# DLRM tower: new standing/moving split per block, a new column order for the moving sums in the `zb` ring, a scheduler rule tied to that ring, and retuned plan constants

A Trainium2 kernel in raw Bass, reviewed for correctness before it was run.

## The reference

~~~python
import numpy as np
import jax
import jax.numpy as jnp
def _softmax(x, axis=-1):
    return jax.nn.softmax(x, axis=axis)
def _gelu(x):
    return jax.nn.gelu(x, approximate=True)
def _silu(x):
    return jax.nn.silu(x)
def _sigmoid(x):
    return jax.nn.sigmoid(x)
def _layernorm(x, axis=-1, eps=1e-05):
    m = jnp.mean(x, axis=axis, keepdims=True)
    v = jnp.var(x, axis=axis, keepdims=True)
    return (x - m) / jnp.sqrt(v + eps)
def _scatter_add(tgt, idx, src, axis=0):
    return tgt.at[idx].add(src)
def _segment_sum(src, seg, n):
    return jax.ops.segment_sum(src, seg, n)
kernel_name = 'mk_dlrm_tower_d1_rec_r8_758a94'
def setup_inputs(seed: int=0):
    np.random.seed(seed)
    _w = jnp.asarray
    def _rec_inputs():
        import jax
        import jax.numpy as jnp
        _tk = jax.random.key(seed)
        dense_ctx = jax.random.normal(jax.random.fold_in(_tk, 190), (2048, 16), jnp.float32)
        ids = jnp.stack([jax.random.randint(jax.random.fold_in(_tk, 200 + f), (2048,), 0, v, jnp.int32) for f, v in enumerate([1000, 1250, 1000, 12500, 12500, 1000, 1000, 1000, 12500, 12500, 1000, 125000, 1250, 125000, 1000, 1250, 1250, 1250, 125000, 12500, 1000, 12500, 1250, 1000, 1000, 12500, 1000, 1000, 1000, 12500, 1000, 1000, 1000, 1000, 1000, 1000, 1000, 1250, 1250, 1000])], axis=1)
        tbl_0 = 0.05 * jax.random.normal(jax.random.fold_in(_tk, 500 + 0), (1000, 64), jnp.float32)
        tbl_1 = 0.05 * jax.random.normal(jax.random.fold_in(_tk, 500 + 1), (1250, 64), jnp.float32)
        tbl_2 = 0.05 * jax.random.normal(jax.random.fold_in(_tk, 500 + 2), (1000, 64), jnp.float32)
        tbl_3 = 0.05 * jax.random.normal(jax.random.fold_in(_tk, 500 + 3), (12500, 64), jnp.float32)
        tbl_4 = 0.05 * jax.random.normal(jax.random.fold_in(_tk, 500 + 4), (12500, 64), jnp.float32)
        tbl_5 = 0.05 * jax.random.normal(jax.random.fold_in(_tk, 500 + 5), (1000, 64), jnp.float32)
        tbl_6 = 0.05 * jax.random.normal(jax.random.fold_in(_tk, 500 + 6), (1000, 64), jnp.float32)
        tbl_7 = 0.05 * jax.random.normal(jax.random.fold_in(_tk, 500 + 7), (1000, 64), jnp.float32)
        tbl_8 = 0.05 * jax.random.normal(jax.random.fold_in(_tk, 500 + 8), (12500, 64), jnp.float32)
        tbl_9 = 0.05 * jax.random.normal(jax.random.fold_in(_tk, 500 + 9), (12500, 64), jnp.float32)
        tbl_10 = 0.05 * jax.random.normal(jax.random.fold_in(_tk, 500 + 10), (1000, 64), jnp.float32)
        tbl_11 = 0.05 * jax.random.normal(jax.random.fold_in(_tk, 500 + 11), (125000, 64), jnp.float32)
        tbl_12 = 0.05 * jax.random.normal(jax.random.fold_in(_tk, 500 + 12), (1250, 64), jnp.float32)
        tbl_13 = 0.05 * jax.random.normal(jax.random.fold_in(_tk, 500 + 13), (125000, 64), jnp.float32)
        tbl_14 = 0.05 * jax.random.normal(jax.random.fold_in(_tk, 500 + 14), (1000, 64), jnp.float32)
        tbl_15 = 0.05 * jax.random.normal(jax.random.fold_in(_tk, 500 + 15), (1250, 64), jnp.float32)
        tbl_16 = 0.05 * jax.random.normal(jax.random.fold_in(_tk, 500 + 16), (1250, 64), jnp.float32)
        tbl_17 = 0.05 * jax.random.normal(jax.random.fold_in(_tk, 500 + 17), (1250, 64), jnp.float32)
        tbl_18 = 0.05 * jax.random.normal(jax.random.fold_in(_tk, 500 + 18), (125000, 64), jnp.float32)
        tbl_19 = 0.05 * jax.random.normal(jax.random.fold_in(_tk, 500 + 19), (12500, 64), jnp.float32)
        tbl_20 = 0.05 * jax.random.normal(jax.random.fold_in(_tk, 500 + 20), (1000, 64), jnp.float32)
        tbl_21 = 0.05 * jax.random.normal(jax.random.fold_in(_tk, 500 + 21), (12500, 64), jnp.float32)
        tbl_22 = 0.05 * jax.random.normal(jax.random.fold_in(_tk, 500 + 22), (1250, 64), jnp.float32)
        tbl_23 = 0.05 * jax.random.normal(jax.random.fold_in(_tk, 500 + 23), (1000, 64), jnp.float32)
        tbl_24 = 0.05 * jax.random.normal(jax.random.fold_in(_tk, 500 + 24), (1000, 64), jnp.float32)
        tbl_25 = 0.05 * jax.random.normal(jax.random.fold_in(_tk, 500 + 25), (12500, 64), jnp.float32)
        tbl_26 = 0.05 * jax.random.normal(jax.random.fold_in(_tk, 500 + 26), (1000, 64), jnp.float32)
        tbl_27 = 0.05 * jax.random.normal(jax.random.fold_in(_tk, 500 + 27), (1000, 64), jnp.float32)
        tbl_28 = 0.05 * jax.random.normal(jax.random.fold_in(_tk, 500 + 28), (1000, 64), jnp.float32)
        tbl_29 = 0.05 * jax.random.normal(jax.random.fold_in(_tk, 500 + 29), (12500, 64), jnp.float32)
        tbl_30 = 0.05 * jax.random.normal(jax.random.fold_in(_tk, 500 + 30), (1000, 64), jnp.float32)
        tbl_31 = 0.05 * jax.random.normal(jax.random.fold_in(_tk, 500 + 31), (1000, 64), jnp.float32)
        tbl_32 = 0.05 * jax.random.normal(jax.random.fold_in(_tk, 500 + 32), (1000, 64), jnp.float32)
        tbl_33 = 0.05 * jax.random.normal(jax.random.fold_in(_tk, 500 + 33), (1000, 64), jnp.float32)
        tbl_34 = 0.05 * jax.random.normal(jax.random.fold_in(_tk, 500 + 34), (1000, 64), jnp.float32)
        tbl_35 = 0.05 * jax.random.normal(jax.random.fold_in(_tk, 500 + 35), (1000, 64), jnp.float32)
        tbl_36 = 0.05 * jax.random.normal(jax.random.fold_in(_tk, 500 + 36), (1000, 64), jnp.float32)
        tbl_37 = 0.05 * jax.random.normal(jax.random.fold_in(_tk, 500 + 37), (1250, 64), jnp.float32)
        tbl_38 = 0.05 * jax.random.normal(jax.random.fold_in(_tk, 500 + 38), (1250, 64), jnp.float32)
        tbl_39 = 0.05 * jax.random.normal(jax.random.fold_in(_tk, 500 + 39), (1000, 64), jnp.float32)
        _rk = jax.random.fold_in(_tk, 7)
        W_top1 = 0.0354441 * jax.random.normal(jax.random.fold_in(_tk, 801), (796, 512), jnp.float32)
        W_top2 = 0.0441942 * jax.random.normal(jax.random.fold_in(_tk, 802), (512, 256), jnp.float32)
        W_top3 = 0.0625 * jax.random.normal(jax.random.fold_in(_tk, 803), (256, 1), jnp.float32)
        b_top1 = jnp.zeros((512,), jnp.float32)
        b_top2 = jnp.zeros((256,), jnp.float32)
        return (dense_ctx, ids, tbl_0, tbl_1, tbl_2, tbl_3, tbl_4, tbl_5, tbl_6, tbl_7, tbl_8, tbl_9, tbl_10, tbl_11, tbl_12, tbl_13, tbl_14, tbl_15, tbl_16, tbl_17, tbl_18, tbl_19, tbl_20, tbl_21, tbl_22, tbl_23, tbl_24, tbl_25, tbl_26, tbl_27, tbl_28, tbl_29, tbl_30, tbl_31, tbl_32, tbl_33, tbl_34, tbl_35, tbl_36, tbl_37, tbl_38, tbl_39, W_top1, b_top1, W_top2, b_top2, W_top3)
    dense_ctx, ids, tbl_0, tbl_1, tbl_2, tbl_3, tbl_4, tbl_5, tbl_6, tbl_7, tbl_8, tbl_9, tbl_10, tbl_11, tbl_12, tbl_13, tbl_14, tbl_15, tbl_16, tbl_17, tbl_18, tbl_19, tbl_20, tbl_21, tbl_22, tbl_23, tbl_24, tbl_25, tbl_26, tbl_27, tbl_28, tbl_29, tbl_30, tbl_31, tbl_32, tbl_33, tbl_34, tbl_35, tbl_36, tbl_37, tbl_38, tbl_39, W_top1, b_top1, W_top2, b_top2, W_top3 = _rec_inputs()
    def _L0_rec_setup():
        import jax, jax.numpy as jnp
        import numpy as np
        def _pair_indices(num_fields):
            i_idx, j_idx = np.triu_indices(num_fields, k=1)
            return (jnp.asarray(i_idx), jnp.asarray(j_idx))
        key = jax.random.key(seed)
        k1, k2 = jax.random.split(key)
        B, F, D = (256, 40, 64)
        P = F * (F - 1) // 2
        x = jax.random.normal(k1, (B, F, D), dtype=jnp.float32)
        W = jax.random.normal(k2, (P, D, D), dtype=jnp.float32) * (1.0 / np.sqrt(D))
        return {'x': x, 'W': W}
    _L0_rec_all = _L0_rec_setup()
    _L0_rec_in = {k: v for k, v in _L0_rec_all.items() if k in ('W',)}
    del _L0_rec_all
    return {'dense_ctx': dense_ctx, 'ids': ids, 'tbl_0': tbl_0, 'tbl_1': tbl_1, 'tbl_2': tbl_2, 'tbl_3': tbl_3, 'tbl_4': tbl_4, 'tbl_5': tbl_5, 'tbl_6': tbl_6, 'tbl_7': tbl_7, 'tbl_8': tbl_8, 'tbl_9': tbl_9, 'tbl_10': tbl_10, 'tbl_11': tbl_11, 'tbl_12': tbl_12, 'tbl_13': tbl_13, 'tbl_14': tbl_14, 'tbl_15': tbl_15, 'tbl_16': tbl_16, 'tbl_17': tbl_17, 'tbl_18': tbl_18, 'tbl_19': tbl_19, 'tbl_20': tbl_20, 'tbl_21': tbl_21, 'tbl_22': tbl_22, 'tbl_23': tbl_23, 'tbl_24': tbl_24, 'tbl_25': tbl_25, 'tbl_26': tbl_26, 'tbl_27': tbl_27, 'tbl_28': tbl_28, 'tbl_29': tbl_29, 'tbl_30': tbl_30, 'tbl_31': tbl_31, 'tbl_32': tbl_32, 'tbl_33': tbl_33, 'tbl_34': tbl_34, 'tbl_35': tbl_35, 'tbl_36': tbl_36, 'tbl_37': tbl_37, 'tbl_38': tbl_38, 'tbl_39': tbl_39, 'W_top1': W_top1, 'b_top1': b_top1, 'W_top2': W_top2, 'b_top2': b_top2, 'W_top3': W_top3, 'L0_rec_W': _L0_rec_in['W']}
def reference(dense_ctx, ids, tbl_0, tbl_1, tbl_2, tbl_3, tbl_4, tbl_5, tbl_6, tbl_7, tbl_8, tbl_9, tbl_10, tbl_11, tbl_12, tbl_13, tbl_14, tbl_15, tbl_16, tbl_17, tbl_18, tbl_19, tbl_20, tbl_21, tbl_22, tbl_23, tbl_24, tbl_25, tbl_26, tbl_27, tbl_28, tbl_29, tbl_30, tbl_31, tbl_32, tbl_33, tbl_34, tbl_35, tbl_36, tbl_37, tbl_38, tbl_39, W_top1, b_top1, W_top2, b_top2, W_top3, L0_rec_W):
    import jax
    import jax.numpy as jnp
    def _L0_rec_ref(x, W):
        import jax, jax.numpy as jnp
        import numpy as np
        def _pair_indices(num_fields):
            i_idx, j_idx = np.triu_indices(num_fields, k=1)
            return (jnp.asarray(i_idx), jnp.asarray(j_idx))
        B, F, D = x.shape
        i_idx, j_idx = _pair_indices(F)
        vi = x[:, i_idx, :]
        vj = x[:, j_idx, :]
        viW = jnp.einsum('bpd,pde->bpe', vi, W)
        out = jnp.einsum('bpe,bpe->bp', viW, vj)
        return out
    e = jnp.stack([tbl_0[ids[:, 0]], tbl_1[ids[:, 1]], tbl_2[ids[:, 2]], tbl_3[ids[:, 3]], tbl_4[ids[:, 4]], tbl_5[ids[:, 5]], tbl_6[ids[:, 6]], tbl_7[ids[:, 7]], tbl_8[ids[:, 8]], tbl_9[ids[:, 9]], tbl_10[ids[:, 10]], tbl_11[ids[:, 11]], tbl_12[ids[:, 12]], tbl_13[ids[:, 13]], tbl_14[ids[:, 14]], tbl_15[ids[:, 15]], tbl_16[ids[:, 16]], tbl_17[ids[:, 17]], tbl_18[ids[:, 18]], tbl_19[ids[:, 19]], tbl_20[ids[:, 20]], tbl_21[ids[:, 21]], tbl_22[ids[:, 22]], tbl_23[ids[:, 23]], tbl_24[ids[:, 24]], tbl_25[ids[:, 25]], tbl_26[ids[:, 26]], tbl_27[ids[:, 27]], tbl_28[ids[:, 28]], tbl_29[ids[:, 29]], tbl_30[ids[:, 30]], tbl_31[ids[:, 31]], tbl_32[ids[:, 32]], tbl_33[ids[:, 33]], tbl_34[ids[:, 34]], tbl_35[ids[:, 35]], tbl_36[ids[:, 36]], tbl_37[ids[:, 37]], tbl_38[ids[:, 38]], tbl_39[ids[:, 39]]], axis=1)
    z = _L0_rec_ref(e, L0_rec_W)
    z = z.reshape(z.shape[0], -1)
    h = jnp.concatenate([z, dense_ctx], axis=1)
    h = jnp.maximum(h @ W_top1 + b_top1, 0.0)
    h = jnp.maximum(h @ W_top2 + b_top2, 0.0)
    y = h @ W_top3
    return y
_drawn_inputs = setup_inputs
def setup_inputs(seed=0):
    import zlib
    import numpy as np
    out = dict(_drawn_inputs(seed))
    spreads = {'b_top1': (0.0, 0.1), 'b_top2': (0.0, 0.1)}
    factors = {}
    for name, (base, spread) in spreads.items():
        noise = np.random.default_rng([zlib.crc32(name.encode()), seed]).standard_normal(out[name].shape)
        drawn = base * np.exp(spread * noise) if base else spread * noise
        out[name] = jnp.asarray(drawn.astype(out[name].dtype))
    for name, factor in factors.items():
        out[name] = (out[name] * factor).astype(out[name].dtype)
    return out
~~~

## The kernel before

This version passed the check below.

Parts that the change does not touch are left out, as marked.

~~~python
from contextlib import ExitStack
import concourse.bass as bass
import numpy as np
from concourse import mybir
ALU = mybir.AluOpType
ACT = mybir.ActivationFunctionType
AX = mybir.AxisListType
F32 = mybir.dt.float32
I32 = mybir.dt.int32
P = 128
FIELDS, DIM = 40, 64
DUOS = FIELDS // 2
QUADS = DUOS // 4
BLOCK = 512
SUBS = BLOCK // P
NB = 4
H1, H2 = 512, 256
M1, M2 = H1 // P, H2 // P
MOVED = [(0, 4, 3, 4, 6), (0, 4, 5, 5, 12), (0, 4, 5, 5, 12), (0, 4, 5, 5, 12)]
FOLD = 2 * 8
HALF = 2
X_SLOTS = 24
ROW_SLOTS = 12
WF_SLOTS, WR_SLOTS, WI_SLOTS = 4, 2, 2
U_SLOTS = 3
FPROD_SLOTS = 9
RPROD_SLOTS = {'V': 2, 'A': 3, 'P': 2}
HOT = 4
HOT_PARTS = 125
HOT_LOADS = [slice(0, 112), slice(112, 125)]
HOT_FIELDS = [2 * (DUOS - 1 - n) + par for n in range(HOT) for par in range(2)]
TABLE_ROWS = {32: 1000, 33: 1000, 34: 1000, 35: 1000, 36: 1000, 37: 1250, 38: 1250, 39: 1000}
HOT_SPLIT = [TABLE_ROWS[f] // HOT_PARTS for f in HOT_FIELDS]
HOT_AT = [DIM * sum(HOT_SPLIT[:i]) for i in range(len(HOT_SPLIT) + 1)]
HOT_STEPS = [(2 * n + par, c) for n in range(HOT) for c in range(max(HOT_SPLIT[2 * n:2 * n + 2]))
             for par in range(2) if c < HOT_SPLIT[2 * n + par]]
HOT_END = [max(i for i, (h, _) in enumerate(HOT_STEPS) if h // 2 == n) + 1 for n in range(HOT)]
HOT_SLOTS = 14
Z_TILES = 64
STRIPS = 4
Z_HALVES = Z_TILES // (2 * HALF)
DENSE = 16
class Shape:
    def __init__(self, moved):
        self.moved = moved
        self.standing = [("F", n, k) for n in range(DUOS) for k in range(moved[n // 4], n)]
        self.chunks = [(q, k) for q in range(QUADS) for k in range(moved[q])]
        self.moving = [unit for q in range(QUADS) for unit in
                       [("R", c, s) for c, (of, _) in enumerate(self.chunks) if of == q for s in range(SUBS)]
                       + [("I", q, 0)]]
        self.nf, self.nr, self.nc = len(self.standing), len(self.moving), len(self.chunks)
        self.halves, self.tiles = self.nf // HALF, 2 * self.nf
        self.zf = -(-self.tiles // Z_TILES)
        self.r_pairs = self.nc * FOLD + DUOS
        self.zr = -(-self.r_pairs // P)
        self.zk = self.zf + self.zr
        self.dense_chunk, self.dense_row = self.zk - 1, self.r_pairs % P
        assert self.nf % HALF == 0 and 0 < self.dense_row <= P - DENSE
        self.f_last = {n: max(f for f, (_, m, k) in enumerate(self.standing) if n in (m, k)) for n in range(DUOS)}
        self.r_last = {n: max(r for r, (kind, c, _) in enumerate(self.moving) if n in self.stands(kind, c))
                       for n in range(DUOS)}
        self.quad_r = {q: max(r for r, (kind, c, _) in enumerate(self.moving) if self.quad_of(kind, c) == q)
                       for q in range(QUADS)}
        self.until = [1 + max(r for r, (kind, n, _) in enumerate(self.moving)
                              if self.first_column(kind, n) < P * (c + 1)) for c in range(self.zr)]
    def quad_of(self, kind, n):
        return n if kind == "I" else self.chunks[n][0]
    def stands(self, kind, n):
        return list(range(4 * n, 4 * n + 4)) if kind == "I" else [self.chunks[n][1]]
    def first_column(self, kind, n):
        return FOLD * self.nc + 4 * n if kind == "I" else FOLD * n
    def z_rows(self, k):
        if k == self.dense_chunk:
            return self.dense_row + DENSE
        return P if k < self.zf else min(P, self.r_pairs - P * (k - self.zf))
    def tile_pairs(self, f, half):
        _, n, k = self.standing[f]
        i, j = 2 * (DUOS - 1 - n) + half, 2 * (DUOS - 1 - k)
        return (i, j), (i, j + 1)
    def moving_pair(self, c, half, e):
        q, k = self.chunks[c]
        return 2 * (DUOS - 1 - 4 * q - e // 2) + e % 2, 2 * (DUOS - 1 - k) + half
KINDS = sorted(set(MOVED))
SHAPES = [Shape(moved) for moved in MOVED]
KIND_OF = [KINDS.index(moved) for moved in MOVED]
ZK, ZR = max(shape.zk for shape in SHAPES), max(shape.zr for shape in SHAPES)
Z_RING = 9 - ZR
ZB_SLOTS = 5
def starts(counts):
    return [sum(counts[:b]) for b in range(NB + 1)]
F_FROM, R_FROM = starts([shape.nf for shape in SHAPES]), starts([shape.nr for shape in SHAPES])
HALF_FROM, Z_FROM = starts([shape.halves for shape in SHAPES]), starts([shape.zf for shape in SHAPES])
ZR_FROM = starts([shape.zr for shape in SHAPES])
F_CHUNKS = [(b, c) for b in range(NB) for c in range(SHAPES[b].halves)]
R_CHUNKS = [(b, c) for b in range(NB) for c in range(SHAPES[b].nc)]
ZR_CHUNKS = [(b, c) for b in range(NB) for c in range(SHAPES[b].zr)]
KIND_F = [sum(Shape(moved).halves for moved in KINDS[:i]) for i in range(len(KINDS))]
KIND_R = [sum(Shape(moved).nc for moved in KINDS[:i]) for i in range(len(KINDS))]
W1_COLS, W2_COLS = ZK * H1, M1 * H2
def pair_index(i, j):
    return i * (2 * FIELDS - i - 1) // 2 + j - i - 1
# ... lines 102 to 116 left out
    return np.concatenate(out)
def lay_moving(w):
    out = []
    for shape in map(Shape, KINDS):
        part = np.zeros((shape.nc, P, 8, DIM), np.float32)
        for c in range(shape.nc):
            for half in range(2):
                for e in range(8):
                    part[c, half * DIM:(half + 1) * DIM, e] = w[pair_index(*shape.moving_pair(c, half, e))].T
        out.append(part.reshape(shape.nc, P, 8 * DIM))
    return np.concatenate(out)
def lay_inner(w):
    out = np.zeros((QUADS, P, 2, DIM), np.float32)
    for q in range(QUADS):
        for a in range(4):
            one = w[pair_index(*inner_pair(4 * q + a))]
            half = a // 2
            out[q, half * DIM:(half + 1) * DIM, a % 2] = one.T if half else one
    return out.reshape(QUADS, P, 2 * DIM)
def lay_mlp(w1, b1, w2, b2, w3):
    out = []
    n_pairs = FIELDS * (FIELDS - 1) // 2
    for shape in map(Shape, KINDS):
        lay1 = np.zeros((P, ZK, H1), np.float32)
        for t in range(shape.tiles):
            k, strip, r = z_place(t)
            for par, pair in enumerate(shape.tile_pairs(t // 2, t % 2)):
                lay1[32 * strip + r + par, k] = w1[pair_index(*pair)]
        for c in range(shape.nc):
            for a in range(FOLD):
                row = FOLD * c + a
                lay1[row % P, shape.zf + row // P] = w1[pair_index(*shape.moving_pair(c, a // 8, a % 8))]
        for n in range(DUOS):
            row = shape.first_column("I", n // 4) + n % 4
            lay1[row % P, shape.zf + row // P] = w1[pair_index(*inner_pair(n))]
        lay1[shape.dense_row:shape.dense_row + DENSE, shape.dense_chunk] = w1[n_pairs:]
        lay2 = w2.reshape(M1, P, H2).transpose(1, 0, 2)
        out.append(np.concatenate([lay1.reshape(P, -1), lay2.reshape(P, -1), b1.reshape(M1, P).T,
                                   b2.reshape(M2, P).T, w3.reshape(M2, P).T], axis=1))
    return np.stack(out)
T_UNIT, T_ROUND, T_DUO, T_PASS = 0.858, 0.858, 0.49, 0.858
T_TURN = {"main": {"sum": 0.10, "turn": 0.10}, "sum": {"main": 0.21, "turn": 0.10},
          "turn": {"main": 0.21, "sum": 0.10}}
T_PROD, T_VSUM, T_PART, T_COPY, T_RELU = 1.131, 1.131, 0.48, 0.58, 0.69
T_GATHER, T_ROWS, T_FOLD = 1.25, 2.5, 3.65
T_PACE, T_PACE_FIRST, PACE_OVER, AHEAD_OF = 1.6, 1.6, 6, 1.0
LAG_PE, LAG_DVE, LAG_ACT, LAG_POOL = 0.225, 0.15, 0.09, 0.08
T_FIRST = 4.3
T_INNER = 1.78
T_HOT, T_BUILD, T_TABLE, T_TABLES = 0.423, 0.535, 8.5, 1.6
LEAD, LEAST, ROWS_LEAD = 8, 1, 7
STALL, GAP, SOON = 0.05, 0.2, 0.3
MLP_GAP, MLP_PACE = 5, 20
AHEAD, BEHIND = 2, 25
BACK = 2
SUM_LEAST, SUM_MOST, SUM_WAIT, FOLLOW = 1, 2, 0.0, 0
CHAIN = 0
A_MOST, P_MOST, V_MOST = 2, 2, 2
def tail_of(b):
    return [("l1", b, m) for m in range(M1)] + [("l2", b, m) for m in range(M2)] + [("l3", b, 0)]
def z_before(b, k):
    old = Z_FROM[b] + k - Z_RING
    if old < 0:
        return None
    of = max(a for a in range(NB) if Z_FROM[a] <= old)
    assert of < b or k >= SHAPES[b].zf
    return of if of < b else None
class Plan:
    def __init__(self):
        self.order, self.pool, self.dve, self.act = [], [], [], []
        self.units, self.owner = [], {}
        self.pe_t, self.dve_t, self.act_t, self.pool_t = 0.0, 0.0, 0.0, T_FIRST
        self.prod_at, self.half_at, self.z_at = [], [], []
        self.rsum_at, self.copied, self.arrived, self.turned_at = {}, {}, {}, []
        self.bank_at = 0.0
        self.queue = {e: [] for e in "VAP"}
        self.mine = {e: [] for e in "VAP"}
        self.parts = []
        self.gathered, self.built = 2 * SUBS * HOT, 0
        self.gather_at, self.main_at, self.paced, self.after = [], [], 0, 0
        self.need = 0
        self.f_units, self.r_units = [], []
        self.mode = "main"
        self.steps_at, self.builds_at = [], []
        self.done = {}
    def rows_free(self, v):
        old = v - ROW_SLOTS
        if old < 0:
# ... lines 205 to 212 left out
    def run_pool(self, until):
        while self.pool_t < until:
            v, part = divmod(self.gathered, 2 * SUBS)
            free = self.rows_free(v) if v < DUOS * NB else None
            fold = self.queue["P"][0] if self.queue["P"] else None
            fold_at = max(self.pool_t, self.prod_at[fold]) if fold is not None else None
            hurry = v - self.need < ROWS_LEAD
            gather_at = None
            if free is not None:
                gather_at = max(self.pool_t, free)
                if len(self.gather_at) >= PACE_OVER:
                    gather_at = max(gather_at, self.gather_at[-PACE_OVER] + PACE_OVER * T_PACE)
            if gather_at is not None and (fold is None or gather_at <= fold_at and hurry or
                                          gather_at + T_GATHER < fold_at or gather_at <= fold_at):
                if gather_at >= until:
                    return
                if v >= DUOS:
                    while self.after < len(self.main_at) and self.main_at[self.after] <= gather_at - AHEAD_OF:
                        self.after += 1
                self.pool.append(("gather", v, part, self.after if self.after > self.paced else 0))
                self.paced = max(self.paced, self.after)
                self.gather_at.append(gather_at)
                self.pool_t = gather_at + (T_PACE_FIRST if v < DUOS else T_GATHER)
                self.gathered += 1
                if part == 2 * SUBS - 1:
                    self.arrived[v] = self.pool_t + T_ROWS
            elif fold is not None:
                if fold_at >= until:
                    return
# ... lines 242 to 244 left out
    def fold(self):
        u = self.queue["P"].pop(0)
        self.pool.append(("sum", u, 0, 0))
        self.pool_t = max(self.pool_t, self.prod_at[u]) + T_FOLD
        self.rsum_at[u] = self.pool_t + LAG_POOL
    def part(self):
        u, j = self.parts.pop(0)
        self.act.append(("part", u, j))
        self.act_t = max(self.act_t, self.prod_at[u]) + T_PART
        if j + 2 == FOLD:
            self.rsum_at[u] = self.act_t + LAG_ACT
    def run_act(self, until):
# ... lines 257 to 263 left out
    def vsum(self):
        u = self.queue["V"].pop(0)
        self.dve.append(("sum", u))
        self.dve_t = max(self.dve_t, self.prod_at[u] - LAG_DVE) + T_VSUM
        self.rsum_at[u] = self.dve_t + LAG_DVE
    def slot_free(self, e):
# ... lines 270 to 275 left out
        if e == "A":
            n = sum(w <= u for w, _ in self.parts)
            return max(self.act_t, self.prod_at[u]) + n * T_PART
        if e == "P":
            return max(self.pool_t, self.prod_at[u]) + T_FOLD * (1 + self.queue["P"].index(u))
        return self.dve_t + T_VSUM
    def take(self, u, ready):
        b, kind, n, _ = self.units[u]
        if kind != "F":
            first = DUOS * b + 4 * SHAPES[b].quad_of(kind, n)
            ready = max(ready, *(self.arrived[v] for v in range(first, first + 4)))
            e = self.owner[u] = self.owner_of(ready)
        while self.queue["V"] and max(self.dve_t, self.prod_at[self.queue["V"][0]] - LAG_DVE) + GAP <= ready:
            self.vsum()
        if kind != "F":
            mine = self.mine[e]
            if len(mine) >= RPROD_SLOTS[e]:
                old = mine[-RPROD_SLOTS[e]]
                while old not in self.rsum_at:
                    if e == "A":
                        self.part()
# ... lines 297 to 304 left out
            if e == "A":
                self.parts += [(u, j) for j in range(0, FOLD, 2)]
        else:
            f = len(self.f_units)
# ... lines 309 to 314 left out
    def owner_of(self, ready):
        at = max(ready, self.dve_t)
        v = self.gathered // (2 * SUBS)
        idle = self.rows_free(v) is None if v < DUOS * NB else True
        backlog = len(self.parts) * T_PART + max(0.0, self.act_t - at)
        if self.slot_free("A") <= at and backlog <= A_MOST * T_PART * FOLD / 2:
            return "A"
        if self.slot_free("P") <= at and len(self.queue["P"]) < P_MOST and (v - self.need >= ROWS_LEAD or idle):
            return "P"
        return "V"
    def turn_to(self, mode):
        return 0.0 if self.mode == mode else T_TURN[self.mode][mode]
    def duo_ready(self):
# ... lines 328 to 330 left out
        if v < HOT:
            return T_TABLE + T_TABLES * 2 * v
        if v not in self.arrived:
            return None
        if v >= X_SLOTS:
# ... lines 336 to 387 left out
            return None
        at = self.prod_at[self.f_units[f]]
        return max(at, self.z_at[-1]) if h % Z_HALVES == 0 and self.z_at else at
    def sums_ready(self, at):
        if self.next_half() is None:
            return 0
        b, h = self.next_half()
        n, stop = 0, min(SHAPES[b].halves, (h // Z_HALVES + 1) * Z_HALVES)
        while h + n < stop:
            ready = self.half_ready(b, h + n)
            if ready is None or ready > at:
                break
            n, at = n + 1, at + T_ROUND
        return n
    def do_sums(self, n):
        b, h = self.next_half()
        self.order.append(("sum", b, h, n))
        t = self.pe_t + self.turn_to("sum")
        for i in range(n):
            t = max(t, self.half_ready(b, h + i)) + T_ROUND
            self.half_at.append(t + LAG_PE)
        self.pe_t, self.mode = t, "sum"
        end = h + n
        if end % Z_HALVES == 0 or end == SHAPES[b].halves:
            k = (end - 1) // Z_HALVES
            ready = self.half_at[-1]
            if z_before(b, k) is not None:
                ready = max(ready, self.done["l1", z_before(b, k), M1 - 1])
            self.z_at.append(self.do_act(("z", b, k), ready, T_COPY))
        return b if end == SHAPES[b].halves else None
    def must_step(self, steps):
        if self.next_half() is None or not steps or steps[0][0] not in ("zr", "l1"):
            return False
        b, h = self.next_half()
        old = z_before(b, h // Z_HALVES)
        if old is None or ("l1", old, M1 - 1) in self.done or h % Z_HALVES < Z_HALVES - 4:
            return False
        return steps[0][0] == "zr" or self.step_ready(steps[0]) is not None
    def step_ready(self, ev):
        what, b, n = ev
        at = self.bank_at
        if what == "zr":
            if b and ("l1", b - 1, M1 - 1) not in self.done:
                return None
            if len(self.r_units) < R_FROM[b] + SHAPES[b].until[n]:
                return None
            for u in self.r_units[R_FROM[b]:R_FROM[b + 1]]:
                if SHAPES[b].first_column(*self.units[u][1:3]) < P * (n + 1):
                    if u not in self.rsum_at:
                        return None
                    at = max(at, self.rsum_at[u])
        elif what == "l1":
            at = max(at, self.z_at[Z_FROM[b + 1] - 1]) if len(self.z_at) >= Z_FROM[b + 1] else None
        return at
    def do_step(self, ev):
        what, b, n = ev
        self.order.append(ev)
        if what == "zr":
            while self.step_ready(ev) is None:
                late = [u for u in self.r_units if u not in self.rsum_at and self.units[u][0] == b]
                e = self.owner[late[0]]
                if e == "A":
# ... lines 450 to 452 left out
                else:
                    self.fold()
        passes = {"zr": T_DUO / T_PASS, "l1": SHAPES[b].zk, "l2": M1, "l3": M2}[what]
        ready = self.step_ready(ev)
        self.pe_t = max(self.pe_t + self.turn_to("turn"), ready) + T_PASS * passes
        self.mode = "turn"
        self.done[ev] = self.pe_t + LAG_PE
        self.bank_at = self.do_act(("copy", ev), self.done[ev], T_COPY if what in ("zr", "l3") else T_RELU)
    def do_unit(self, unit):
        u, b = len(self.units), unit[0]
        v = DUOS * b + (unit[2] if unit[1] == "F" else SHAPES[b].stands(*unit[1:3])[-1])
        t = max(self.pe_t + self.turn_to("main"), self.copied[v])
        if u >= U_SLOTS:
            at = self.prod_at[u - U_SLOTS]
            if at > t:
                t = at + 0.1
        self.units.append(unit)
        self.order.append(("unit", b, u))
        self.pe_t, self.mode = t + (T_INNER if unit[1] == "I" else T_UNIT), "main"
        self.main_at.append(self.pe_t)
        self.take(u, self.pe_t + LAG_PE)
    def choose(self, b, f, r):
# ... lines 475 to 481 left out
        due = (f - 4) * shape.nr / (shape.nf - 8) - r
        relaxed = r_known and self.slot_free("A") <= self.pe_t + T_UNIT and len(self.parts) <= 6
        if r_known and (not f_known or due > 0 or due > -AHEAD and relaxed):
            if f_known and due < BEHIND and not relaxed and len(self.queue["V"]) > V_MOST:
                return (b, *shape.standing[f])
            return (b, *shape.moving[r])
        return (b, *shape.standing[f]) if f_known else None
    def run(self):
        steps, step_u, back = [], -MLP_PACE, list(range(HOT))
        for b in range(NB):
            shape, base, f, r = SHAPES[b], DUOS * b, 0, 0
            steps += [("zr", b, c) for c in range(shape.zr)]
            while f < shape.nf or r < shape.nr:
                self.need = base + shape.standing[min(f, shape.nf - 1)][1]
                self.run_pool(self.pe_t)
                self.run_act(self.pe_t)
                u, turned = len(self.units), len(self.turned_at)
                unit = self.choose(b, f, r)
                stall = self.prod_at[u - U_SLOTS] - self.pe_t if u >= U_SLOTS else 0.0
                if unit:
                    v = base + (unit[2] if unit[1] == "F" else shape.stands(*unit[1:3])[-1])
                    stall = max(stall, self.copied[v] - self.pe_t)
                while unit is None and turned not in self.arrived and turned >= HOT:
                    self.run_pool(self.pool_t + 2.0)
                duo_at = self.duo_ready()
                step_at = self.step_ready(steps[0]) if steps and turned > self.need + LEAST else None
                soon = self.pe_t + max(stall, SOON)
                ready = self.sums_ready(self.pe_t + SUM_WAIT)
                wanted = turned < base + DUOS + LEAD and duo_at is not None
                full = len(self.f_units) - FPROD_SLOTS
                if self.must_step(steps):
                    what = "step"
                elif back and turned >= HOT and (stall > STALL or u >= BACK) and self.bank_at <= soon:
                    what = "back"
                elif unit and unit[1] == "F" and full >= 0 and full // HALF >= len(self.half_at):
                    what = "sum"
                elif unit is None:
                    what = "sum" if duo_at is None or ready and duo_at > self.pe_t + 1 else "duo"
                elif wanted and duo_at <= soon and turned <= self.need + LEAST and (
                        stall > STALL or turned <= self.need + 1 and f < shape.nf and
                        base + shape.standing[min(f + 3, shape.nf - 1)][1] >= turned):
                    what = "duo"
                elif step_at is not None and u - step_u >= MLP_PACE and step_at <= soon and (
                        stall > 0 or self.mode != "main"):
                    what = "step"
                elif self.mode == "turn" and FOLLOW and ready >= FOLLOW:
                    what = "sum"
                elif self.mode != "main" and wanted and duo_at <= self.pe_t + 0.15 and turned <= self.need + CHAIN:
                    what = "duo"
                elif stall > STALL and ready >= SUM_LEAST:
                    what = "sum"
                elif stall > STALL and wanted and duo_at <= soon and turned <= self.need + LEAD:
                    what = "duo"
                elif stall > STALL and step_at is not None and step_at <= soon and u - step_u >= MLP_GAP:
                    what = "step"
                else:
                    what = "unit"
                if what == "sum":
                    summed = self.do_sums(min(max(1, ready), SUM_MOST))
                    if summed is not None:
                        at = sum(ev[0] != "zr" or ev[1] <= summed for ev in steps)
                        steps[at:at] = tail_of(summed)
                elif what == "back":
                    self.do_back(back.pop(0))
                elif what == "duo":
                    self.do_duo()
                elif what == "step":
                    ev = steps.pop(0)
                    self.do_step(ev)
                    step_u = u if ev[0] != "zr" else step_u
                else:
                    self.do_unit(unit)
                    if unit[1] == "F":
                        f += 1
                    else:
                        r += 1
        while self.next_half() is not None:
            b, h = self.next_half()
            self.do_sums(min(SHAPES[b].halves, (h // Z_HALVES + 1) * Z_HALVES) - h)
        for ev in steps + tail_of(NB - 1):
            self.do_step(ev)
        while self.parts:
# ... lines 564 to 569 left out
PLAN = Plan().run()
ORDER, POOL, OWNER, ALL = PLAN.order, PLAN.pool, PLAN.owner, PLAN.units
F_UNITS = [u for u, (_, kind, _, _) in enumerate(ALL) if kind == "F"]
R_UNITS = [u for u, (_, kind, _, _) in enumerate(ALL) if kind == "R"]
I_UNITS = [u for u, (_, kind, _, _) in enumerate(ALL) if kind == "I"]
F_AT = {u: f for f, u in enumerate(F_UNITS)}
R_AT = {u: r for r, u in enumerate(R_UNITS)}
I_AT = {u: i for i, u in enumerate(I_UNITS)}
SUMMED = {e: [u for u in range(len(ALL)) if OWNER.get(u) == e] for e in "VAP"}
SUM_AT = {u: i for e in "VAP" for i, u in enumerate(SUMMED[e])}
TURN_AT = {ev: i for i, ev in enumerate(ev for ev in ORDER if ev[0] not in ("unit", "sum"))}
def unit_after(ev):
    return next(n for what, _, n, *_ in ORDER[ORDER.index(ev):] if what == "unit")
W1_AFTER = {unit_after(("l1", b, M1 - 1)): b for b in range(NB - 1) if KIND_OF[b] != KIND_OF[b + 1]}
def last_use(b, n):
    return max(u for u, (c, kind, m, k) in enumerate(ALL)
               if c == b and (n in (m, k) if kind == "F" else n in SHAPES[b].stands(kind, m)))
LAST_USE = {(b, n): last_use(b, n) for b in range(NB) for n in range(DUOS)}
def last_rows_use(b, q):
    return max(u for u, (c, kind, n, _) in enumerate(ALL) if c == b and kind != "F" and SHAPES[b].quad_of(kind, n) == q)
ROWS_USE = {(b, q): last_rows_use(b, q) for b in range(NB) for q in range(QUADS)}
def dlrm_tower(nc, dense_t, ids, first_ids, tables, mlp_w, w_standing, w_moving, w_inner, out):
    first_tail = TURN_AT["l1", NB - 1, 0]
    with ExitStack() as ctx:
        def sb(name, shape, dt=F32):
            return ctx.enter_context(nc.sbuf_tensor(name, shape, dt))
        def psum(name, shape):
            return ctx.enter_context(nc.psum_tensor(name, shape, F32))
        def sem(name):
            return ctx.enter_context(nc.semaphore(name))
# ... lines 600 to 608 left out
        rprod = {e: sb(f"rprod_{e}", [P, RPROD_SLOTS[e], 2, 8 * DIM]) for e in "VAP"}
        zb = sb("zb", [P, ZB_SLOTS, SUBS, P])
        acts = sb("acts", [P, Z_RING + ZR + M1 + M2, BLOCK])
        mlp_sb = sb("mlp_sb", [P, W1_COLS + W2_COLS + M1 + M2 + M2])
# ... lines 613 to 618 left out
        h2_sb = acts[:, Z_RING + ZR + M1:Z_RING + ZR + M1 + M2, :]
        pause = zb[:, ZB_SLOTS - 1, 0:2, :].rearrange("p s c -> p (s c)")
        hot = acts
        hot_ids = [(rows[:, h, :, :].rearrange("p s c -> p (s c)") if h < 4
# ... lines 623 to 666 left out
        def zb_chunk(u):
            b, kind, n, _ = ALL[u]
            k, column = divmod(SHAPES[b].first_column(kind, n), P)
            return ZR_FROM[b] + k, column
        def zb_free(engine, u):
            k, _ = zb_chunk(u)
            if k >= ZB_SLOTS:
                engine.wait_ge(turned, TURN_AT["zr", *ZR_CHUNKS[k - ZB_SLOTS]] + 1)
            elif k == ZB_SLOTS - 1:
                engine.wait_ge(paused, 2 * SUBS * (DUOS - HOT))
        def sum_at(u, j):
            _, kind, _, s = ALL[u]
            k, column = zb_chunk(u)
            if kind == "I":
                s, j = j % SUBS, j // SUBS
            return zb[:, k % ZB_SLOTS, s, column + j:column + j + 1]
        def sums_at(u):
            _, kind, _, s = ALL[u]
            k, column = zb_chunk(u)
            if kind == "I":
                return zb[:, k % ZB_SLOTS, :, column:column + 4].rearrange("p s a -> p a s")
            return zb[:, k % ZB_SLOTS, s:s + 1, column:column + FOLD]
        def products_of(u):
            e = OWNER[u]
# ... lines 691 to 693 left out
        def _(sp):
# ... lines 695 to 707 left out
            def load_inner(i):
                if i >= WI_SLOTS:
                    sp.wait_ge(mains_done, I_UNITS[i - WI_SLOTS] + 1)
                sp.dma_start(wi_ring[:, i % WI_SLOTS, :], w_inner[i % QUADS]).then_inc(wi_in[i % WI_SLOTS], 16)
            def load_table(h):
                f, at = HOT_FIELDS[h], HOT_AT[h]
# ... lines 714 to 728 left out
            for u, (b, kind, _, _) in enumerate(ALL):
                if kind == "R" and R_AT[u] % SUBS == SUBS - 1:
                    if R_AT[u] // SUBS + WR_SLOTS < len(R_CHUNKS):
                        load_moving(R_AT[u] // SUBS + WR_SLOTS)
                elif kind == "I" and I_AT[u] + WI_SLOTS < QUADS * NB:
                    load_inner(I_AT[u] + WI_SLOTS)
                elif kind == "F" and F_AT[u] % HALF == HALF - 1:
# ... lines 736 to 745 left out
        def _(pool):
# ... lines 747 to 750 left out
            for i, split in enumerate(sorted(set(HOT_SPLIT))):
                nc.gpsimd.iota(row_of[:, i, 0:split], pattern=[[1, split]], base=0, channel_multiplier=split,
                               allow_small_or_imprecise_dtypes=True).then_inc(rows_known, 1)
            def gather(v, part, after):
                b, n = divmod(v, DUOS)
# ... lines 756 to 798 left out
        def _(pe):
# ... lines 800 to 825 left out
            copied = set()
            def unit(b, u):
                _, kind, n, k = ALL[u]
                of = [n] if kind == "F" else SHAPES[b].stands(kind, n)
                if (b, of[-1]) not in copied:
                    pe.wait_ge(turn_read, TURN_AT["duo", b, of[-1]] + 1)
                    copied.add((b, of[-1]))
# ... lines 833 to 847 left out
                if kind == "I":
                    for a, s in [(a, s) for a in range(2) for s in range(SUBS)]:
                        to = slice((SUBS * a + s) * DIM, (SUBS * a + s + 1) * DIM)
                        for half, on in enumerate(halves):
                            op = pe.matmul(u_ps[:, bank + half, to],
                                           x[on, x_slot(b, of[2 * half + a]), s * P:(s + 1) * P],
                                           wi_ring[on, I_AT[u] % WI_SLOTS, a * DIM:(a + 1) * DIM],
                                           start=True, stop=True)
                elif kind == "R":
                    for half, on in enumerate(halves):
                        op = pe.matmul(u_ps[:, bank + half, :], x[on, x_slot(b, of[0]), k * P:(k + 1) * P],
                                       wr_ring[on, c % WR_SLOTS, :], start=True, stop=True)
                else:
                    for half, on in enumerate(halves):
                        op = pe.matmul(u_ps[:, bank + half, :],
                                       wf_ring[on, c % WF_SLOTS, f % HALF * P:(f % HALF + 1) * P],
                                       x[on, x_slot(b, n), :], start=True, stop=True)
                op.then_inc(mains_done, 1)
            def back(n):
# ... lines 867 to 872 left out
            def sums(b, first, n):
                shape = SHAPES[b]
                for t in range(2 * HALF * first, 2 * HALF * (first + n)):
                    k, strip, row = z_place(t)
                    f = F_FROM[b] + t // 2
                    if t % 2 == 0:
# ... lines 879 to 882 left out
                    tiles = min(Z_TILES, shape.tiles - Z_TILES * k)
                    op = pe.matmul(z_ps[32 * strip:32 * strip + 32, :], ones[:, 30 - row:62 - row],
                                   fprod[:, f % FPROD_SLOTS, t % 2, :],
                                   start=(r < STRIPS), stop=(r >= tiles - STRIPS))
                    if t % (2 * HALF) == 2 * HALF - 1:
                        op.then_inc(sums_done, 1)
            def turn_z(b, c):
                ev = ("zr", b, c)
                bank = bank_for(ev, TURN_AT[ev])
                columns = min(P, SHAPES[b].r_pairs - P * c)
                for e in "VAP":
                    of = [u for u in SUMMED[e] if ALL[u][0] == b
                          and SHAPES[b].first_column(*ALL[u][1:3]) < P * (c + 1)]
                    if of:
                        pe.wait_ge(r_sums[e], SUM_AT[of[-1]] + 1)
                for s in range(SUBS):
                    op = pe.transpose(bank[0:columns, s * P:(s + 1) * P], zb[:, (ZR_FROM[b] + c) % ZB_SLOTS, s, 0:columns], ident[:])
                op.then_inc(turned, 1)
            def layer_1(b, m):
# ... lines 902 to 904 left out
                if m == 0:
                    pe.wait_ge(mlp_in, 16 * (1 + sum(KIND_OF[a] != KIND_OF[a + 1] for a in range(b))))
                    pe.wait_ge(z_read, Z_FROM[b + 1])
                    pe.wait_ge(turn_read, TURN_AT["zr", b, shape.zr - 1] + 1)
                    pe.wait_ge(dense_in, 16 * (b + 1))
                for k in range(shape.zk):
# ... lines 911 to 933 left out
            for what, b, n, *more in ORDER:
                if what == "duo":
                    duo(b, n)
                elif what == "back":
                    back(n)
                elif what == "unit":
                    unit(b, n)
                elif what == "sum":
                    sums(b, n, more[0])
                elif what == "zr":
                    turn_z(b, n)
                elif what == "l1":
# ... lines 946 to 951 left out
        def _(dve):
# ... lines 953 to 957 left out
            def build(i):
# ... lines 959 to 961 left out
                if i >= HOT_SLOTS:
# ... lines 963 to 965 left out
                    else:
                        dve.wait_ge(hot_used, old + 1 - sum(end <= old for end in HOT_END))
                split = sorted(set(HOT_SPLIT)).index(HOT_SPLIT[h])
                nc.vector.tensor_scalar(hot[0:HOT_PARTS, i % HOT_SLOTS, :], hot_ids[h][0:HOT_PARTS, :],
# ... lines 970 to 973 left out
            def products(u):
# ... lines 975 to 977 left out
                if kind != "F":
# ... lines 979 to 983 left out
                    first = (DUOS * b + 4 * q) % ROW_SLOTS
                    if (b, q) not in landed:
                        if DUOS * b + 4 * q < HOT:
                            dve.wait_ge(turn_read, TURN_AT["back", 0, HOT - 1] + 1)
# ... lines 988 to 1016 left out
            for what, u in PLAN.dve:
                if what == "prod":
                    products(u)
                elif what == "sum":
                    sum_over_d(u)
                else:
# ... lines 1023 to 1026 left out
        def _(act):
# ... lines 1028 to 1035 left out
            def load_dense(b):
                row = SHAPES[b].dense_row
                act.dma_start(z_sb[row:row + DENSE, z_slot(b, SHAPES[b].dense_chunk), :],
                              dense_t[:, BLOCK * b:BLOCK * (b + 1)]).then_inc(dense_in, 16)
            def duo(b, n):
# ... lines 1041 to 1052 left out
            def sum_over_d(u, first):
# ... lines 1054 to 1057 left out
                for j in range(first, first + 2):
                    op = nc.scalar.activation(of[:, j, :], of[:, j, :], ACT.Copy,
                                              accum_out=sum_at(u, j))
                if first + 2 == FOLD:
                    op.then_inc(r_sums["A"], 1)
            def move_z(b, k):
# ... lines 1064 to 1110 left out
def kernel(**inputs):
# ... lines 1112 to 1115 left out
    def dram(name, a):
        arrays[name] = np.ascontiguousarray(a)
        return nc.dram_tensor(name, a.shape, mybir.dt.from_np(arrays[name].dtype), kind="ExternalInput").ap()
# ... lines 1119 to 1130 left out
    out = nc.dram_tensor("out_y", (batch, 1), F32, kind="ExternalOutput").ap()
# ... lines 1132 to 1135 left out
~~~

## The change

The change moves more pair products from the standing form to the moving form, with `MOVED` now (0,4,4,4,7) for the first block and (0,4,4,7,12) for the others. The inner-pair sums of quads 0 to 3 get columns between the moving chunks of quad 3 and those of quad 4, so an early inner unit no longer lands in the last `zb` chunk of its block. `must_step` now makes the planner issue the turn that frees a `zb` slot before any unit whose sums need that slot. The planner's pacing and priority constants are retuned for the new mix.

~~~diff
--- before.py
+++ after.py
@@ -15,9 +15,9 @@
 SUBS = BLOCK // P
 NB = 4
 H1, H2 = 512, 256
 M1, M2 = H1 // P, H2 // P
-MOVED = [(0, 4, 3, 4, 6), (0, 4, 5, 5, 12), (0, 4, 5, 5, 12), (0, 4, 5, 5, 12)]
+MOVED = [(0, 4, 4, 4, 7), (0, 4, 4, 7, 12), (0, 4, 4, 7, 12), (0, 4, 4, 7, 12)]
 FOLD = 2 * 8
 HALF = 2
 X_SLOTS = 24
 ROW_SLOTS = 12
@@ -49,8 +49,9 @@
                        [("R", c, s) for c, (of, _) in enumerate(self.chunks) if of == q for s in range(SUBS)]
                        + [("I", q, 0)]]
         self.nf, self.nr, self.nc = len(self.standing), len(self.moving), len(self.chunks)
         self.halves, self.tiles = self.nf // HALF, 2 * self.nf
+        self.inner_at = sum(moved[:QUADS - 1])
         self.zf = -(-self.tiles // Z_TILES)
         self.r_pairs = self.nc * FOLD + DUOS
         self.zr = -(-self.r_pairs // P)
         self.zk = self.zf + self.zr
@@ -67,9 +68,11 @@
         return n if kind == "I" else self.chunks[n][0]
     def stands(self, kind, n):
         return list(range(4 * n, 4 * n + 4)) if kind == "I" else [self.chunks[n][1]]
     def first_column(self, kind, n):
-        return FOLD * self.nc + 4 * n if kind == "I" else FOLD * n
+        if kind == "I":
+            return FOLD * self.inner_at + 4 * n if n < QUADS - 1 else FOLD * (self.nc + 1)
+        return FOLD * (n + (n >= self.inner_at))
     def z_rows(self, k):
         if k == self.dense_chunk:
             return self.dense_row + DENSE
         return P if k < self.zf else min(P, self.r_pairs - P * (k - self.zf))
@@ -143,9 +146,9 @@
             for par, pair in enumerate(shape.tile_pairs(t // 2, t % 2)):
                 lay1[32 * strip + r + par, k] = w1[pair_index(*pair)]
         for c in range(shape.nc):
             for a in range(FOLD):
-                row = FOLD * c + a
+                row = shape.first_column("R", c) + a
                 lay1[row % P, shape.zf + row // P] = w1[pair_index(*shape.moving_pair(c, a // 8, a % 8))]
         for n in range(DUOS):
             row = shape.first_column("I", n // 4) + n % 4
             lay1[row % P, shape.zf + row // P] = w1[pair_index(*inner_pair(n))]
@@ -158,21 +161,21 @@
 T_TURN = {"main": {"sum": 0.10, "turn": 0.10}, "sum": {"main": 0.21, "turn": 0.10},
           "turn": {"main": 0.21, "sum": 0.10}}
 T_PROD, T_VSUM, T_PART, T_COPY, T_RELU = 1.131, 1.131, 0.48, 0.58, 0.69
 T_GATHER, T_ROWS, T_FOLD = 1.25, 2.5, 3.65
-T_PACE, T_PACE_FIRST, PACE_OVER, AHEAD_OF = 1.6, 1.6, 6, 1.0
+T_PACE, T_PACE_FIRST, PACE_OVER, AHEAD_OF = 1.25, 1.6, 6, 1.0
 LAG_PE, LAG_DVE, LAG_ACT, LAG_POOL = 0.225, 0.15, 0.09, 0.08
 T_FIRST = 4.3
 T_INNER = 1.78
 T_HOT, T_BUILD, T_TABLE, T_TABLES = 0.423, 0.535, 8.5, 1.6
-LEAD, LEAST, ROWS_LEAD = 8, 1, 7
-STALL, GAP, SOON = 0.05, 0.2, 0.3
+LEAD, LEAST, ROWS_LEAD = 8, 2, 5
+STALL, GAP, SOON = 0.02, 0.2, 0.1
 MLP_GAP, MLP_PACE = 5, 20
-AHEAD, BEHIND = 2, 25
+AHEAD, BEHIND = 0, 4
 BACK = 2
-SUM_LEAST, SUM_MOST, SUM_WAIT, FOLLOW = 1, 2, 0.0, 0
+SUM_LEAST, SUM_MOST, SUM_WAIT, FOLLOW = 1, 3, 0.2, 0
 CHAIN = 0
-A_MOST, P_MOST, V_MOST = 2, 2, 2
+A_MOST, P_MOST, V_MOST = 2, 2, 1
 def tail_of(b):
     return [("l1", b, m) for m in range(M1)] + [("l2", b, m) for m in range(M2)] + [("l3", b, 0)]
 def z_before(b, k):
     old = Z_FROM[b] + k - Z_RING
@@ -414,9 +417,14 @@
             if z_before(b, k) is not None:
                 ready = max(ready, self.done["l1", z_before(b, k), M1 - 1])
             self.z_at.append(self.do_act(("z", b, k), ready, T_COPY))
         return b if end == SHAPES[b].halves else None
-    def must_step(self, steps):
+    def must_step(self, steps, unit):
+        if unit and unit[1] != "F":
+            b = unit[0]
+            c = ZR_FROM[b] + SHAPES[b].first_column(*unit[1:3]) // P - ZB_SLOTS
+            if c >= 0 and ("zr", *ZR_CHUNKS[c]) not in self.done:
+                return True
         if self.next_half() is None or not steps or steps[0][0] not in ("zr", "l1"):
             return False
         b, h = self.next_half()
         old = z_before(b, h // Z_HALVES)
@@ -508,9 +516,9 @@
                 soon = self.pe_t + max(stall, SOON)
                 ready = self.sums_ready(self.pe_t + SUM_WAIT)
                 wanted = turned < base + DUOS + LEAD and duo_at is not None
                 full = len(self.f_units) - FPROD_SLOTS
-                if self.must_step(steps):
+                if self.must_step(steps, unit):
                     what = "step"
                 elif back and turned >= HOT and (stall > STALL or u >= BACK) and self.bank_at <= soon:
                     what = "back"
                 elif unit and unit[1] == "F" and full >= 0 and full // HALF >= len(self.half_at):
~~~

## The check

The check is the build for the chip, then a run in the instruction-level simulator with its race detector on. The run must end, and the outputs must be finite and agree with the reference within bounds. The ways it can end:

A. it passes
B. a data race: two accesses to the same memory (SBUF, PSUM or DRAM) that nothing orders, a PSUM bank conflict among them
C. a semaphore race: a wait that different increments can meet, or an increment or clear that is not ordered with a wait and can change what the wait sees
D. deadlock or hang: instructions wait on each other for ever, whether the build finds the cycle, the simulator stops, or the run times out
E. NaN or inf turns up in an output or on the way
F. wrong values: finite, but they differ from the reference by more than the check allows
G. a read of memory that was never written or still holds another tile's data, or an access out of bounds
H. the build refuses the kernel: no space, an operand or instruction that the hardware rules do not allow, or a check of the builder such as low-precision accumulation
I. the chip stops the program with an error

## The review, before the run

**Shapes.**
- Block 0: `nc`=19, `nf`=190-76=114, `halves`=57, `tiles`=228, `zf`=4. `r_pairs`=324 gives `zr`=3 and `dense_row`=68.
- Blocks 1 to 3: `nc`=27, `nf`=82, `halves`=41, `tiles`=164, `zf`=3. `r_pairs`=452 gives `zr`=4 and `dense_row`=68.
- Both asserts hold: `nf` is even and 68 <= 112. `ZK`=7, `ZR`=4, `Z_RING`=5, `Z_FROM` and `ZR_FROM` equal the old values, so `acts` and `mlp_sb` keep their sizes and slots.
- Every `moved[q]` is at most 4q, so each pair is covered once with i<j.

**Column map.**
- Block 0 (`inner_at`=12): R0-11 take 0..191, I0-3 take 192..207, R12-18 take 208..319, I4 takes 320..323.
- Others (`inner_at`=15): R0-14 take 0..239, I0-3 take 240..255, R15-26 take 256..447, I4 takes 448..451.
- There is no gap, no overlap and no unit straddling 128. `turn_z` therefore reads only written columns.
- `lay_mlp` now uses `shape.first_column("R", c) + a`. `zb_chunk`, `until`, `step_ready` and `turn_z` already call `first_column`, so weights and sums agree.

**Dense rows.** The last turn writes rows 0..67 and the dense DMA writes 68..83. `z_rows` gives 84. These are disjoint and complete.

**zb ring, writers against the turn.** `turn_z` waits on `r_sums[e]` for the last unit with a column below `P * (c + 1)`. Each engine sums in unit order, so that count covers chunk c even with inner columns in the middle. A writer of global chunk k>=5 waits for the turn of k-5 through `zb_free`. Chunk 4, which now holds I0-3 of block 1, waits for `paused` to reach 128. Those pauses belong to the first block's gathers, issued before the rows of block 1.

**Deadlock over zb (least trust).** I0 of block 2 lands in chunk 7+1=8 and needs chunk 3, `("zr",1,0)`. I0 of block 3 needs chunk 7, `("zr",2,0)`. The old layout needed (1,2) and (2,2) there, so the new order is looser.

`must_step` puts the turn ahead of the unit in PE order, and every required turn belongs to an earlier block. All its units are already emitted, and `do_step` flushes late sums before placing the turn's copy. The entry is still in `steps`, so `pop(0)` cannot find it empty.

A forced `l1` is ready, because `tail_of` is inserted only after `z_at` is complete. A forced `zr` has its predecessor's `l1` ahead of it in `steps`.

**z ring.** The last z tile now has 9 halves, so the `Z_HALVES - 4` guard never fires in it. The old 11 did not fire either in blocks 1 to 3. Block 2's last tile needs `l1` of block 1, and block 3's needs that of block 2. A block has 195 units, four `l1` steps at pace 20 cost about 80, and DVE at 1.131 against PE at 0.858 gives stalls to place them in. `SUM_MOST`=3 from h%16<=11 ends at 14 at most, before a full tile closes.

**Duplicate tail.** If block 3's sums ended inside the main loop, `tail_of` would be added twice. With `BEHIND`=4, at f=81 `due` is 117.6-r, at least 4 for every remaining r, so moving units drain first and the last unit is F.

**PSUM.** Partial tiles have 36 matmuls, nine per strip. The first four start and the last four stop. The Trainium skill's "PSUM — Partial Sum Buffer" page says a start clears only the written quadrants of a bank, so the four strips are independent.

**Other buffers.** `fprod` is guarded by the `full // HALF` test. `x`, rows and `rprod` slots use known plan times. Standing, moving and inner weight loads into a used slot wait on `mains_done`. Early sums into `zb` follow I0's product, which waits for the last `back`. `T_PACE` changes plan times, and through them the order and the pacing of the gathers. Numerics stay fp32, with a different split of the same sums.

Residual risk is a plan the new constants drive into a corner, in scheduler lines not shown.

Chances: A 78, B 4, C 2, D 7, E 1, F 3, G 2, H 3, I 0.
Forecast: A

## The result

The version passed the check. It also gave the right result on a Trainium2 chip.

## An earlier try

An earlier version of this change deadlocked:

~~~text
DeadlockException: Deadlock detected!
simulate(): machine quiescent with 5 timeline(s) still parked — deadlock:
  core 0 I-10009: parked on SemWait { wait: SyncWait { sync_type: semaphore, id: 151, ant_name: Some("mains_done"), wait_mode: sem_ge_imm, wait_value: Some(206), wait_reg: None }, receive_overhead_ns: 11 }
  core 0 I-13150: parked on SemWait { wait: SyncWait { sync_type: semaphore, id: 149, ant_name: Some("turned"), wait_mode: sem_ge_imm, wait_value: Some(38), wait_reg: None }, receive_overhead_ns: 4 }
  core 0 I-1691: parked on SemWait { wait: SyncWait { sync_type: semaphore, id: 151, ant_name: Some("mains_done"), wait_mode: sem_ge_imm, wait_value: Some(207), wait_reg: None }, receive_overhead_ns: 8 }
  core 0 I-258: parked on SemWait { wait: SyncWait { sync_type: semaphore, id: 151, ant_name: Some("mains_done"), wait_mode: sem_ge_imm, wait_value: Some(207), wait_reg: None }, receive_overhead_ns: 0 }
  core 0 I-5616: parked on SemWait { wait: SyncWait { sync_type: semaphore, id: 150, ant_name: Some("turn_read"), wait_mode: sem_ge_imm, wait_value: Some(31), wait_reg: None }, receive_overhead_ns: 12 }
  Core 0: PE waits for ACT, ACT waits for PE.
[cut]
~~~

From that version to this one:

~~~diff
--- before.py
+++ after.py
@@ -44,37 +44,40 @@
     def __init__(self, moved):
         self.moved = moved
         self.standing = [("F", n, k) for n in range(DUOS) for k in range(moved[n // 4], n)]
         self.chunks = [(q, k) for q in range(QUADS) for k in range(moved[q])]
         self.moving = [unit for q in range(QUADS) for unit in
                        [("R", c, s) for c, (of, _) in enumerate(self.chunks) if of == q for s in range(SUBS)]
                        + [("I", q, 0)]]
         self.nf, self.nr, self.nc = len(self.standing), len(self.moving), len(self.chunks)
         self.halves, self.tiles = self.nf // HALF, 2 * self.nf
+        self.inner_at = sum(moved[:QUADS - 1])
         self.zf = -(-self.tiles // Z_TILES)
         self.r_pairs = self.nc * FOLD + DUOS
         self.zr = -(-self.r_pairs // P)
         self.zk = self.zf + self.zr
         self.dense_chunk, self.dense_row = self.zk - 1, self.r_pairs % P
         assert self.nf % HALF == 0 and 0 < self.dense_row <= P - DENSE
         self.f_last = {n: max(f for f, (_, m, k) in enumerate(self.standing) if n in (m, k)) for n in range(DUOS)}
         self.r_last = {n: max(r for r, (kind, c, _) in enumerate(self.moving) if n in self.stands(kind, c))
                        for n in range(DUOS)}
         self.quad_r = {q: max(r for r, (kind, c, _) in enumerate(self.moving) if self.quad_of(kind, c) == q)
                        for q in range(QUADS)}
         self.until = [1 + max(r for r, (kind, n, _) in enumerate(self.moving)
                               if self.first_column(kind, n) < P * (c + 1)) for c in range(self.zr)]
     def quad_of(self, kind, n):
         return n if kind == "I" else self.chunks[n][0]
     def stands(self, kind, n):
         return list(range(4 * n, 4 * n + 4)) if kind == "I" else [self.chunks[n][1]]
     def first_column(self, kind, n):
-        return FOLD * self.nc + 4 * n if kind == "I" else FOLD * n
+        if kind == "I":
+            return FOLD * self.inner_at + 4 * n if n < QUADS - 1 else FOLD * (self.nc + 1)
+        return FOLD * (n + (n >= self.inner_at))
     def z_rows(self, k):
         if k == self.dense_chunk:
             return self.dense_row + DENSE
         return P if k < self.zf else min(P, self.r_pairs - P * (k - self.zf))
     def tile_pairs(self, f, half):
         _, n, k = self.standing[f]
         i, j = 2 * (DUOS - 1 - n) + half, 2 * (DUOS - 1 - k)
         return (i, j), (i, j + 1)
     def moving_pair(self, c, half, e):
@@ -138,19 +141,19 @@
     n_pairs = FIELDS * (FIELDS - 1) // 2
     for shape in map(Shape, KINDS):
         lay1 = np.zeros((P, ZK, H1), np.float32)
         for t in range(shape.tiles):
             k, strip, r = z_place(t)
             for par, pair in enumerate(shape.tile_pairs(t // 2, t % 2)):
                 lay1[32 * strip + r + par, k] = w1[pair_index(*pair)]
         for c in range(shape.nc):
             for a in range(FOLD):
-                row = FOLD * c + a
+                row = shape.first_column("R", c) + a
                 lay1[row % P, shape.zf + row // P] = w1[pair_index(*shape.moving_pair(c, a // 8, a % 8))]
         for n in range(DUOS):
             row = shape.first_column("I", n // 4) + n % 4
             lay1[row % P, shape.zf + row // P] = w1[pair_index(*inner_pair(n))]
         lay1[shape.dense_row:shape.dense_row + DENSE, shape.dense_chunk] = w1[n_pairs:]
         lay2 = w2.reshape(M1, P, H2).transpose(1, 0, 2)
         out.append(np.concatenate([lay1.reshape(P, -1), lay2.reshape(P, -1), b1.reshape(M1, P).T,
                                    b2.reshape(M2, P).T, w3.reshape(M2, P).T], axis=1))
     return np.stack(out)
@@ -409,19 +412,24 @@
         self.pe_t, self.mode = t, "sum"
         end = h + n
         if end % Z_HALVES == 0 or end == SHAPES[b].halves:
             k = (end - 1) // Z_HALVES
             ready = self.half_at[-1]
             if z_before(b, k) is not None:
                 ready = max(ready, self.done["l1", z_before(b, k), M1 - 1])
             self.z_at.append(self.do_act(("z", b, k), ready, T_COPY))
         return b if end == SHAPES[b].halves else None
-    def must_step(self, steps):
+    def must_step(self, steps, unit):
+        if unit and unit[1] != "F":
+            b = unit[0]
+            c = ZR_FROM[b] + SHAPES[b].first_column(*unit[1:3]) // P - ZB_SLOTS
+            if c >= 0 and ("zr", *ZR_CHUNKS[c]) not in self.done:
+                return True
         if self.next_half() is None or not steps or steps[0][0] not in ("zr", "l1"):
             return False
         b, h = self.next_half()
         old = z_before(b, h // Z_HALVES)
         if old is None or ("l1", old, M1 - 1) in self.done or h % Z_HALVES < Z_HALVES - 4:
             return False
         return steps[0][0] == "zr" or self.step_ready(steps[0]) is not None
     def step_ready(self, ev):
         what, b, n = ev
@@ -503,19 +511,19 @@
                     stall = max(stall, self.copied[v] - self.pe_t)
                 while unit is None and turned not in self.arrived and turned >= HOT:
                     self.run_pool(self.pool_t + 2.0)
                 duo_at = self.duo_ready()
                 step_at = self.step_ready(steps[0]) if steps and turned > self.need + LEAST else None
                 soon = self.pe_t + max(stall, SOON)
                 ready = self.sums_ready(self.pe_t + SUM_WAIT)
                 wanted = turned < base + DUOS + LEAD and duo_at is not None
                 full = len(self.f_units) - FPROD_SLOTS
-                if self.must_step(steps):
+                if self.must_step(steps, unit):
                     what = "step"
                 elif back and turned >= HOT and (stall > STALL or u >= BACK) and self.bank_at <= soon:
                     what = "back"
                 elif unit and unit[1] == "F" and full >= 0 and full // HALF >= len(self.half_at):
                     what = "sum"
                 elif unit is None:
                     what = "sum" if duo_at is None or ready and duo_at > self.pe_t + 1 else "duo"
                 elif wanted and duo_at <= soon and turned <= self.need + LEAST and (
                         stall > STALL or turned <= self.need + 1 and f < shape.nf and
~~~

## Which parts matter

Each of these was run through the same check:

- the change without its part at lines 71 to 147 (from `return FOLD * self.nc + 4 * n if kind == "I" else FOLD * n`) of the kernel before: passed the check

## Why

**What decides it.** Two runs bracket the repair. The earlier try had the same `MOVED` and plan constants but neither the new column order nor the new rule in `must_step`, and it deadlocked. The change without the column order, but with the rule, passed. With this split and these constants the rule is therefore enough without the column order. The column order without the rule is not run.

**The earlier deadlock.** The tool says "PE waits for ACT, ACT waits for PE". Of the parked waits, `turn_read` >= 31 fits PE, which waits on that semaphore in `unit`. `turned` >= 38 fits ACT, through `engine.wait_ge(turned, TURN_AT["zr", *ZR_CHUNKS[k - ZB_SLOTS]] + 1)`. This assignment is an inference, since ACT's own lines are left out.

Block 0 has 114 + 81 = 195 units, and `mains_done` had not reached 206. PE had therefore issued at most about ten units of block 1. Among so few, the only moving units possible are I0 and the first R chunks.

With the old `first_column`, I0 starts at 16 * 27 = 432, which is chunk 3 of the block and global chunk 3 + 3 = 6. Its slot is freed by chunk 1, that is `("zr", 0, 1)`. The early R chunks land in global chunk 3 and wait for no turn.

In code order, ACT's wait for turn index 37 then stands before its copy of turn index 30. PE's wait for that copy stands before its own turn 37. Each holds what the other needs.

**How the rule closes it.** Before any moving unit, `must_step` computes `c = ZR_FROM[b] + SHAPES[b].first_column(*unit[1:3]) // P - ZB_SLOTS` and returns True while that turn is not in `self.done`. It is the first branch of the choice in `run`, so steps are popped until the turn is in `ORDER` ahead of the unit. `do_step` also places the turn's copy through `do_act`, before the unit's sums can be queued. The wait on `turned` in `zb_free` then always points backwards in the plan.

**The column order.** It moves I0 of block 1 to column 240, global chunk 4, which waits on `paused` instead of on a turn. In block 2, I0 goes from needing `("zr", 1, 2)` to needing `("zr", 1, 0)`. The one-`FOLD` gap fits because four early quads at four columns each are exactly 16.

`lay_mlp` had to follow. Had it kept `row = FOLD * c + a`, R chunks from `inner_at` on would have found their weights 16 rows away, which is a wrong result (not run). The turn's wait takes `of[-1]`, the last unit with a column below `P * (c + 1)`, so it stays right with inner columns in mid-chunk.

**Other places.** `dense_row` is 68 for both shapes, so the dense rows 68 to 83 do not meet the turned rows 0 to 67. The z ring and its starts keep their numbers.

**Not settled.** No run says whether the new `MOVED` or one of the constants (`LEAST`, `AHEAD`, `SOON` and others) brought on the earlier deadlock. No run says whether the column order alone would have removed it.

## On a chip

The result states that this version also gave the right result on a Trainium2 chip, so the simulator pass is backed there. The planner's times choose the order of the instructions, the engine of each moving sum and the pacing of the gathers, while the printed waits on `turned`, `turn_read` and `r_sums` hold at any speed. This rests on the result and the code.

## The review in hindsight

The forecast was right, and the deciding step was "`must_step` puts the turn ahead of the unit in PE order, and every required turn belongs to an earlier block". The place named as deserving least trust, the `zb` ring, is where the earlier try most likely hung.

Two steps were loose. The paragraph on deadlock over `zb` worked out I0 of blocks 2 and 3 only; the paragraph before it placed I0 of block 1 in the new order. Neither said that under the old order I0 of block 1 falls in global chunk 6 and needs `("zr", 0, 1)`, the case the earlier try points to. The review rightly called the new order "looser", but did not say whether the rule would be enough without it. The run without the layout shows that the rule was enough.

The step "moving units drain first and the last unit is F" leaned on `due` alone. In `choose` a standing unit is also returned when `r_known` is false, so that argument was incomplete. The pass shows no harm from it.

## What to carry to other kernels

When a host-side planner orders the work of several engines, check whether each wait for a ring slot points to an event already placed in the plan. Include the first moving unit of every block, with the slot number worked out. Here the new split and constants, in the old column order, deadlocked without such a rule and passed with it, so retuned plan constants deserve the same check as changed semaphores. When a layout is permuted, follow the column function into every user, the packing of the weights included.
